# Transformer layer: multi-head attention, layer norms and gated low-rank feed-forward

A Trainium2 kernel in raw Bass, and a series of changes to it. Each change is traced through the code, then its result is given.

The kernel runs 32 batches of a transformer layer, each as eight head pairs, and each of its five engines has its own instruction stream; after some setup, the four compute engines run a first batch, a loop of middle batches, a last batch and a drain. The tensor engine computes scores for the current pair, transposes the probabilities of the pair before, and multiplies by V two pairs behind; the previous batch's output projection and feed-forward are interleaved on `bank_a` and `bank_b`. Float32 operands of the large projections are split into a float32r high part, written by the scalar engine, and a low part, written by the vector engine. The vector engine also takes row maxima, reciprocals and layer-norm statistics, GpSimd scales the probabilities, and the two share the layer-norm arithmetic. Counting semaphores are the only order between engines; in the batch bodies nearly every wait computes its count from the batch `i` or the running pair number `g = PAIRS * i + p`.

## The inputs

The reference program's inputs, by name, type and shape:

~~~text
L0_attn_x: float32 [32, 256, 128]
L0_attn_W_Q: float32 [16, 64, 128]
L0_attn_b_Q: float32 [16, 64]
L0_attn_W_K: float32 [16, 64, 128]
L0_attn_b_K: float32 [16, 64]
L0_attn_W_V: float32 [16, 64, 128]
L0_attn_b_V: float32 [16, 64]
L0_attn_W_O: float32 [16, 128, 64]
L0_attn_b_O: float32 [128]
L0_ffn_weight: float32 [128, 128]
L0_ffn_gate_w: float32 [8, 128]
L0_ffn_lora_U: float32 [8, 16, 128]
L0_ffn_lora_V: float32 [8, 128, 16]
~~~

## The kernel

This version passes the check below.

~~~python
import concourse.bass as bass
from concourse import mybir
from contextlib import ExitStack
F32 = mybir.dt.float32
F32R = mybir.dt.float32r
ALU = mybir.AluOpType
ACT = mybir.ActivationFunctionType
AX = mybir.AxisListType
B, T, D = 32, 256, 128
H, DH = 16, 64
E, R = 8, 16
P = 128
NT = T // P
PAIRS = H * DH // P
HALF = H * DH // 2
TG = E * R + E
EPS = 1e-5
SCORE_SCALE = DH ** -0.5
LORA_SCALE = 1.0 / R
FIRST_X = 4
B_Q, B_K, B_V, B_O = 0, PAIRS, 2 * PAIRS, 3 * PAIRS
F_W, F_TG, F_V = 0, D, D + TG
FIRST, MIDDLE, LAST, DRAIN = range(4)
def after(engine, sem, count):
    if not (isinstance(count, int) and count <= 0):
        engine.wait_ge(sem, count)
def transformer_layer(nc, x, w_q, w_k, w_v, w_o, biases, ffn_w, out):
    ctx = ExitStack()
    with ctx:
        def sb(name, shape, dt=F32):
            return ctx.enter_context(nc.sbuf_tensor(name, shape, dt))
        def bank(name):
            return ctx.enter_context(nc.psum_tensor(name, [P, 512], F32))
        def sem(name):
            return ctx.enter_context(nc.semaphore(name))
        stage = {n: sb(f"stage_{n}", [P, H * DH]) for n in "qkvo"}
        w_hi = {n: sb(f"w{n}_hi", [P, H * DH], F32R) for n in "qkvo"}
        w_lo = {n: sb(f"w{n}_lo", [P, H * DH], F32R) for n in "qkvo"}
        bias = sb("bias", [P, 3 * PAIRS + 1])
        ffn = sb("ffn", [P, D + TG + D])
        ident = sb("ident", [P, P])
        neg_half = sb("neg_half", [P, NT])
        x_all = sb("x_all", [P, B * NT * D])
        xn = sb("xn", [P, NT * D])
        xt_hi = sb("xt_hi", [P, T], F32R)
        xt_lo = sb("xt_lo", [P, T], F32R)
        q_hi = [sb(f"q_hi{n}", [P, T], F32R) for n in range(2)]
        q_lo = [sb(f"q_lo{n}", [P, T], F32R) for n in range(2)]
        k_hi = [sb(f"k_hi{n}", [P, T], F32R) for n in range(2)]
        k_lo = [sb(f"k_lo{n}", [P, T], F32R) for n in range(2)]
        v_sb = sb("v_sb", [P, NT, H * DH])
        probs = [[sb(f"probs{n}{h}", [P, NT, T]) for h in range(2)] for n in range(2)]
        probs_t = [[sb(f"probs_t{n}{h}", [P, NT, T]) for h in range(2)] for n in range(2)]
        neg_max = [[sb(f"neg_max{n}{h}", [P, NT]) for h in range(2)] for n in range(2)]
        row_sum = [[sb(f"row_sum{n}{h}", [P, NT]) for h in range(2)] for n in range(2)]
        inv_sum = [[sb(f"inv_sum{n}{h}", [P, NT]) for h in range(2)] for n in range(2)]
        o_hi = sb("o_hi", [P, PAIRS, T], F32R)
        o_lo = sb("o_lo", [P, PAIRS, T], F32R)
        yt = sb("yt", [P, T])
        y = sb("y", [P, NT * D])
        x1 = sb("x1", [P, NT * D])
        x1n = sb("x1n", [P, NT * D])
        x1t = sb("x1t", [P, T])
        tg = sb("tg", [P, NT, TG])
        gate_neg_max = sb("gate_neg_max", [P, NT])
        gate_exp = sb("gate_exp", [P, NT, E])
        gate_sum = sb("gate_sum", [P, NT])
        gate_inv = sb("gate_inv", [P, NT])
        gate = sb("gate", [P, NT, E])
        u = sb("u", [P, NT * E * R])
        ut = sb("ut", [P, T])
        z = sb("z", [P, NT * D])
        out_sb = sb("out_sb", [P, NT * D])
        stats = [sb(f"stats{n}", [P, NT, 6]) for n in range(4)]
        stats_seen = sb("stats_seen", [P, 1])
        mean_var = [sb(f"mean_var{n}", [P, NT, 2]) for n in range(4)]
        var_eps = [sb(f"var_eps{n}", [P, NT]) for n in range(4)]
        rstd = [sb(f"rstd{n}", [P, NT]) for n in range(4)]
        scores_ps = [[bank(f"scores{n}{h}") for h in range(2)] for n in range(2)]
        probs_t_ps = [bank(f"probs_t_ps{h}") for h in range(2)]
        bank_a = bank("bank_a")
        bank_b = bank("bank_b")
        x_loaded = [sem(f"x_loaded{n}") for n in range(2)]
        w_loaded = {n: sem(f"w_loaded_{n}") for n in "qkvo"}
        bias_loaded = sem("bias_loaded")
        ffn_loaded = sem("ffn_loaded")
        zeroed = sem("zeroed")
        constants_ready = sem("constants_ready")
        bias_scaled = sem("bias_scaled")
        w_hi_ready = {n: sem(f"w_hi_ready_{n}") for n in "qkvo"}
        w_lo_ready = {n: sem(f"w_lo_ready_{n}") for n in "qkvo"}
        ffn_scaled = sem("ffn_scaled")
        qk_projected = sem("qk_projected")
        qk_hi_ready = sem("qk_hi_ready")
        qk_lo_ready = sem("qk_lo_ready")
        o_projected = sem("o_projected")
        o_hi_ready = sem("o_hi_ready")
        o_lo_ready = sem("o_lo_ready")
        probs_t_copied = [sem(f"probs_t_copied{h}") for h in range(2)]
        scores_ready = sem("scores_ready")
        max_ready = sem("max_ready")
        exp_ready = sem("exp_ready")
        inv_ready = sem("inv_ready")
        probs_ready = sem("probs_ready")
        probs_transposed = sem("probs_transposed")
        xn_centred = sem("xn_centred")
        xn_ready = sem("xn_ready")
        x_transposed = sem("x_transposed")
        xt_hi_ready = sem("xt_hi_ready")
        xt_lo_ready = sem("xt_lo_ready")
        v_projected = sem("v_projected")
        v_copied_act = sem("v_copied_act")
        v_copied_dve = sem("v_copied_dve")
        yt_projected = sem("yt_projected")
        yt_ready = sem("yt_ready")
        y_transposed = sem("y_transposed")
        y_copied = sem("y_copied")
        y_normed = sem("y_normed")
        x1_ready = sem("x1_ready")
        x1n_ready = sem("x1n_ready")
        x1_transposed = sem("x1_transposed")
        x1t_ready = sem("x1t_ready")
        tg_projected = sem("tg_projected")
        tg_copied = sem("tg_copied")
        gate_max_ready = sem("gate_max_ready")
        gate_exp_ready = sem("gate_exp_ready")
        gate_inv_ready = sem("gate_inv_ready")
        gate_ready = sem("gate_ready")
        u_ready = sem("u_ready")
        u_transposed = sem("u_transposed")
        ut_ready = sem("ut_ready")
        z_projected = sem("z_projected")
        z_copied = sem("z_copied")
        z_centred = sem("z_centred")
        z_normed = sem("z_normed")
        out_ready = sem("out_ready")
        out_stored = sem("out_stored")
        stats_ready = [sem(f"stats_ready{n}") for n in range(4)]
        mean_var_ready = [sem(f"mean_var_ready{n}") for n in range(4)]
        var_eps_ready = [sem(f"var_eps_ready{n}") for n in range(4)]
        rstd_ready = [sem(f"rstd_ready{n}") for n in range(4)]
        LN_X, LN_Y, LN_X1, LN_Z = range(4)
        def tile(buffer, j):
            return buffer[:, j * P:(j + 1) * P]
        def x_tiles(b):
            return x_all[:, bass.ds(b * (NT * D), NT * D)]
        def head_rows(h):
            return slice(h * DH, (h + 1) * DH)
        def pair_cols(pair):
            return slice(pair * P, (pair + 1) * P)
        def has_scores(mode):
            return mode != DRAIN
        def has_trailing(p, mode, lag):
            return p < lag if mode == DRAIN else not (mode == FIRST and p < lag)
        def has_next_qk(p, mode):
            return mode != DRAIN and (p + 2 < PAIRS or mode != LAST)
        def has_next(mode):
            return mode in (FIRST, MIDDLE)
        def has_previous(mode):
            return mode != FIRST
        def run(engine, body):
            body(0, FIRST)
            with engine.Fori(1, B - 1) as i:
                body(i, MIDDLE)
            body(B - 1, LAST)
            body(B, DRAIN)
        block = ctx.enter_context(nc.Block())
        @block.sync
        def _(sp):
            x_v = x.rearrange("b (p j) d -> p b (j d)", j=NT)
            out_v = out.rearrange("b (p j) d -> p b (j d)", j=NT)
            x_sb = x_all[:, :].rearrange("p (b n) -> p b n", b=B)
            sp.dma_start(x_sb[:, 0:FIRST_X, :], x_v[:, 0:FIRST_X, :]).then_inc(x_loaded[0], 16)
            sp.dma_start(stage["q"][:, :], w_q).then_inc(w_loaded["q"], 16)
            sp.dma_start(stage["k"][:, :], w_k).then_inc(w_loaded["k"], 16)
            sp.dma_start(bias[:, :], biases).then_inc(bias_loaded, 16)
            sp.dma_start(stage["v"][:, :], w_v).then_inc(w_loaded["v"], 16)
            sp.dma_start(stage["o"][:, :], w_o).then_inc(w_loaded["o"], 16)
            sp.dma_start(ffn[:, :], ffn_w).then_inc(ffn_loaded, 16)
            sp.dma_start(x_sb[:, FIRST_X:B, :], x_v[:, FIRST_X:B, :]).then_inc(x_loaded[1], 16)
            with sp.Fori(0, B) as b:
                sp.wait_ge(out_ready, b + 1)
                sp.dma_start(out_v[:, bass.ds(b, 1), :].rearrange("p b n -> p (b n)"),
                             out_sb[:, :]).then_inc(out_stored, 16)
            sp.wait_ge(out_stored, 16 * B)
        @block.tensor
        def _(pe):
            def project_qk(pair):
                for n, w in enumerate("qk"):
                    dst = bank_a[:, n * T:(n + 1) * T]
                    cols = pair_cols(pair)
                    nc.tensor.matmul(dst, w_hi[w][:, cols], xt_hi[:, :], start=True, stop=False)
                    nc.tensor.matmul(dst, w_hi[w][:, cols], xt_lo[:, :], start=False, stop=False)
                    last = nc.tensor.matmul(dst, w_lo[w][:, cols], xt_hi[:, :], start=False, stop=True)
                last.then_inc(qk_projected, 1)
            def transpose_tiles(dst, src):
                for j in range(NT):
                    last = nc.tensor.transpose(tile(dst, j), tile(src, j), ident[:, :])
                return last
            def project_v(dst, j, half):
                cols = slice(half * HALF, (half + 1) * HALF)
                nc.tensor.matmul(dst[:, :], tile(xt_hi, j), w_hi["v"][:, cols], start=True, stop=False)
                nc.tensor.matmul(dst[:, :], tile(xt_hi, j), w_lo["v"][:, cols], start=False, stop=False)
                nc.tensor.matmul(dst[:, :], tile(xt_lo, j), w_hi["v"][:, cols], start=False,
                                 stop=True).then_inc(v_projected, 1)
            pe.wait_ge(constants_ready, 1)
            pe.wait_ge(xn_ready, 1)
            transpose_tiles(bank_a, xn).then_inc(x_transposed, 1)
            pe.wait_ge(w_lo_ready["q"], 1)
            pe.wait_ge(w_lo_ready["k"], 1)
            for pair in range(2):
                if pair == 0:
                    pe.wait_ge(xt_lo_ready, 1)
                else:
                    pe.wait_ge(qk_lo_ready, 1)
                project_qk(pair)
            pe.wait_ge(w_lo_ready["v"], 1)
            pe.wait_ge(w_lo_ready["o"], 1)
            pe.wait_ge(ffn_scaled, 1)
            def body(i, mode):
                for p in range(PAIRS):
                    g = PAIRS * i + p
                    par = p % 2
                    last_pair = min(p + 1, PAIRS - 1) if mode == LAST else p + 1
                    bank_a_free = (qk_lo_ready, PAIRS * i + last_pair + 1)
                    if mode == DRAIN:
                        bank_a_free = (z_copied, B - 1)
                    bank_b_free = (o_lo_ready, g - 2)
                    if mode == DRAIN:
                        bank_b_free = (o_lo_ready, PAIRS * B + min(p - 2, 0))
                    if has_scores(mode):
                        after(pe, qk_lo_ready, g + 1)
                        after(pe, exp_ready, 2 * (g - 1))
                        for j in range(NT):
                            for n, (a, b) in enumerate(((q_hi, k_hi), (q_hi, k_lo), (q_lo, k_hi))):
                                for h in range(2):
                                    last = nc.tensor.matmul(
                                        scores_ps[par][h][:, j * T:(j + 1) * T],
                                        tile(a[par], j)[head_rows(h), :], b[par][head_rows(h), :],
                                        start=(n == 0), stop=(n == 2))
                                    if j == NT - 1 and n == 2:
                                        last.then_inc(scores_ready, 1)
                    if p == 0 and has_scores(mode):
                        pe.wait_ge(*bank_a_free)
                        project_v(bank_a, 0, 0)
                        bank_a_free = (v_copied_act, 2 * i + 1)
                    if p == 2 and has_previous(mode):
                        pe.wait_ge(*bank_a_free)
                        pe.wait_ge(o_lo_ready, PAIRS * i)
                        for pair in range(PAIRS):
                            cols = pair_cols(pair)
                            for n, (w, o) in enumerate(((w_hi, o_hi), (w_hi, o_lo), (w_lo, o_hi))):
                                last = nc.tensor.matmul(
                                    bank_a[:, 0:T], w["o"][:, cols], o[:, pair, :],
                                    start=(pair == 0 and n == 0), stop=(pair == PAIRS - 1 and n == 2))
                        last.then_inc(yt_projected, 1)
                        bank_a_free = (yt_ready, i)
                    if p == 3 and has_scores(mode):
                        pe.wait_ge(*bank_a_free)
                        project_v(bank_a, 1, 1)
                        bank_a_free = (v_copied_act, 2 * i + 2)
                    if p == 5 and has_previous(mode):
                        pe.wait_ge(*bank_a_free)
                        pe.wait_ge(x1n_ready, i)
                        transpose_tiles(bank_a, x1n).then_inc(x1_transposed, 1)
                        bank_a_free = (x1t_ready, i)
                    if p == 6 and has_next(mode):
                        pe.wait_ge(*bank_a_free)
                        pe.wait_ge(xn_ready, i + 2)
                        transpose_tiles(bank_a, xn).then_inc(x_transposed, 1)
                        bank_a_free = (xt_lo_ready, i + 2)
                    if p == 7 and has_previous(mode):
                        pe.wait_ge(*bank_a_free)
                        pe.wait_ge(ut_ready, i)
                        for j in range(NT):
                            nc.tensor.matmul(tile(bank_a, j), tile(x1t, j), ffn[:, F_W:F_W + D],
                                             start=True, stop=False)
                            last = nc.tensor.matmul(tile(bank_a, j), tile(ut, j), ffn[:, F_V:F_V + D],
                                                    start=False, stop=True)
                        last.then_inc(z_projected, 1)
                        bank_a_free = (z_copied, i)
                    if has_trailing(p, mode, 1):
                        for h in range(2):
                            pe.wait_ge(probs_ready, 2 * (g - 1) + h + 1)
                            after(pe, probs_t_copied[h], g - 1)
                            for j in range(NT):
                                for s in range(NT):
                                    last = nc.tensor.transpose(
                                        probs_t_ps[h][:, s * T + j * P:s * T + (j + 1) * P],
                                        probs[1 - par][h][:, j, s * P:(s + 1) * P], ident[:, :])
                            last.then_inc(probs_transposed, 1)
                    if p == 0 and has_scores(mode):
                        after(pe, *bank_b_free)
                        project_v(bank_b, 1, 0)
                        bank_b_free = (v_copied_dve, 2 * i + 1)
                    if p == 2 and has_scores(mode):
                        after(pe, *bank_b_free)
                        project_v(bank_b, 0, 1)
                        bank_b_free = (v_copied_dve, 2 * i + 2)
                    if p == 3 and has_previous(mode):
                        pe.wait_ge(*bank_b_free)
                        pe.wait_ge(yt_ready, i)
                        transpose_tiles(bank_b, yt).then_inc(y_transposed, 1)
                        bank_b_free = (y_copied, i)
                    if p == 5 and has_previous(mode):
                        pe.wait_ge(*bank_b_free)
                        pe.wait_ge(x1t_ready, i)
                        for j in range(NT):
                            last = nc.tensor.matmul(bank_b[:, j * TG:(j + 1) * TG], tile(x1t, j),
                                                    ffn[:, F_TG:F_TG + TG], start=True, stop=True)
                        last.then_inc(tg_projected, 1)
                        bank_b_free = (tg_copied, i)
                    if p == 6 and has_previous(mode):
                        pe.wait_ge(*bank_b_free)
                        pe.wait_ge(u_ready, i)
                        transpose_tiles(bank_b, u).then_inc(u_transposed, 1)
                        bank_b_free = (ut_ready, i)
                    if has_next_qk(p, mode):
                        if p == PAIRS - 2:
                            pe.wait_ge(xt_lo_ready, i + 2)
                        pe.wait_ge(*bank_a_free)
                        project_qk((p + 2) % PAIRS)
                    if has_trailing(p, mode, 2):
                        pair = (p - 2) % PAIRS
                        for h in range(2):
                            pe.wait_ge(probs_t_copied[h], g - 1)
                        after(pe, *bank_b_free)
                        if p == 2:
                            pe.wait_ge(v_copied_act, 2 * i + 1)
                            pe.wait_ge(v_copied_dve, 2 * i + 1)
                        if p == 6:
                            pe.wait_ge(v_copied_act, 2 * i + 2)
                            pe.wait_ge(v_copied_dve, 2 * i + 2)
                        for s in range(NT):
                            for h in range(2):
                                last = nc.tensor.matmul(
                                    bank_b[head_rows(h), 0:T],
                                    v_sb[:, s, pair * P + h * DH:pair * P + (h + 1) * DH],
                                    probs_t[par][h][:, s, :], start=(s == 0), stop=(s == NT - 1))
                        last.then_inc(o_projected, 1)
            run(pe, body)
        @block.scalar
        def _(act):
            def qk_hi(pair, par, g):
                act.wait_ge(qk_projected, g + 1)
                nc.scalar.activation(q_hi[par][:, :], bank_a[:, 0:T], ACT.Identity,
                                     bias=bias[:, B_Q + pair:B_Q + pair + 1])
                nc.scalar.activation(k_hi[par][:, :], bank_a[:, T:2 * T], ACT.Identity,
                                     bias=bias[:, B_K + pair:B_K + pair + 1]).then_inc(qk_hi_ready, 1)
            act.wait_ge(bias_loaded, 16)
            nc.scalar.mul(bias[:, B_Q:B_Q + PAIRS], bias[:, B_Q:B_Q + PAIRS],
                          SCORE_SCALE).then_inc(bias_scaled, 1)
            for n in "qk":
                act.wait_ge(w_loaded[n], 16)
                nc.scalar.mul(w_hi[n][:, :], stage[n][:, :],
                              SCORE_SCALE if n == "q" else 1.0).then_inc(w_hi_ready[n], 1)
            act.wait_ge(x_transposed, 1)
            nc.scalar.copy(xt_hi[:, :], bank_a[:, 0:T]).then_inc(xt_hi_ready, 1)
            for n in "vo":
                act.wait_ge(w_loaded[n], 16)
                nc.scalar.copy(w_hi[n][:, :], stage[n][:, :]).then_inc(w_hi_ready[n], 1)
            act.wait_ge(ffn_loaded, 16)
            nc.scalar.mul(ffn[:, F_V:F_V + D], ffn[:, F_V:F_V + D], LORA_SCALE).then_inc(ffn_scaled, 1)
            act.wait_ge(bias_scaled, 1)
            for pair in range(2):
                qk_hi(pair, pair, pair)
            def body(i, mode):
                for p in range(PAIRS):
                    g = PAIRS * i + p
                    par = p % 2
                    def exponentials(h):
                        act.wait_ge(max_ready, 2 * g + h + 1)
                        after(act, probs_transposed, 2 * (g - 2) + h + 1)
                        for j in range(NT):
                            last = nc.scalar.activation(
                                probs[par][h][:, j, :], scores_ps[par][h][:, j * T:(j + 1) * T],
                                ACT.Exp, bias=neg_max[par][h][:, j:j + 1],
                                accum_out=row_sum[par][h][:, j:j + 1])
                        last.then_inc(exp_ready, 1)
                    if has_trailing(p, mode, 3):
                        pair = (p - 3) % PAIRS
                        act.wait_ge(o_projected, g - 2)
                        nc.scalar.activation(o_hi[:, pair, :], bank_b[:, 0:T], ACT.Identity,
                                             bias=bias[:, B_V + pair:B_V + pair + 1]
                                             ).then_inc(o_hi_ready, 1)
                    if p == 6 and has_next(mode):
                        act.wait_ge(x_transposed, i + 2)
                        nc.scalar.copy(xt_hi[:, :], bank_a[:, 0:T]).then_inc(xt_hi_ready, 1)
                    if has_scores(mode):
                        exponentials(0)
                    if p == 0 and has_scores(mode):
                        act.wait_ge(v_projected, 4 * i + 1)
                        nc.scalar.copy(v_sb[:, 0, 0:HALF], bank_a[:, :]).then_inc(v_copied_act, 1)
                    if p == 2 and has_previous(mode):
                        if has_scores(mode):
                            exponentials(1)
                        act.wait_ge(yt_projected, i)
                        nc.scalar.activation(yt[:, :], bank_a[:, 0:T], ACT.Identity,
                                             bias=bias[:, B_O:B_O + 1]).then_inc(yt_ready, 1)
                    if p == 3 and has_scores(mode):
                        act.wait_ge(v_projected, 4 * i + 4)
                        nc.scalar.copy(v_sb[:, 1, HALF:2 * HALF], bank_a[:, :]).then_inc(v_copied_act, 1)
                    if p == 5 and has_previous(mode):
                        act.wait_ge(x1_transposed, i)
                        nc.scalar.copy(x1t[:, :], bank_a[:, 0:T]).then_inc(x1t_ready, 1)
                    if has_trailing(p, mode, 1):
                        act.wait_ge(probs_transposed, 2 * (g - 1) + 1)
                        after(act, o_projected, g - 2)
                        nc.scalar.copy(probs_t[1 - par][0][:, :, :].rearrange("p s q -> p (s q)"),
                                       probs_t_ps[0][:, :]).then_inc(probs_t_copied[0], 1)
                    if p == 6 and has_previous(mode):
                        act.wait_ge(u_transposed, i)
                        nc.scalar.copy(ut[:, :], bank_b[:, 0:T]).then_inc(ut_ready, 1)
                    if has_scores(mode) and not (p == 2 and has_previous(mode)):
                        exponentials(1)
                    if p == 5 and has_previous(mode):
                        act.wait_ge(gate_max_ready, i)
                        for j in range(NT):
                            last = nc.scalar.activation(gate_exp[:, j, :], tg[:, j, E * R:TG], ACT.Exp,
                                                        bias=gate_neg_max[:, j:j + 1],
                                                        accum_out=gate_sum[:, j:j + 1])
                        last.then_inc(gate_exp_ready, 1)
                    if has_next_qk(p, mode):
                        qk_hi((p + 2) % PAIRS, par, g + 2)
            run(act, body)
        @block.vector
        def _(dve):
            def f32(ap):
                return ap.bitcast(F32)
            def qk_lo(pair, par, g):
                dve.wait_ge(qk_hi_ready, g + 1)
                nc.vector.scalar_tensor_tensor(q_lo[par][:, :], bank_a[:, 0:T],
                                               bias[:, B_Q + pair:B_Q + pair + 1],
                                               f32(q_hi[par][:, :]), ALU.add, ALU.subtract)
                nc.vector.scalar_tensor_tensor(k_lo[par][:, :], bank_a[:, T:2 * T],
                                               bias[:, B_K + pair:B_K + pair + 1],
                                               f32(k_hi[par][:, :]), ALU.add, ALU.subtract
                                               ).then_inc(qk_lo_ready, 1)
            def ln_stats(ln, src, count):
                for j in range(NT):
                    last = nc.vector.bn_stats(stats[ln][:, j, :], tile(src, j))
                last.then_inc(stats_ready[ln], 1)
                dve.wait_ge(stats_ready[ln], count)
                nc.vector.tensor_copy(stats_seen[:, :], stats[ln][:, NT - 1, 0:1])
                for j in range(NT):
                    last = nc.vector.bn_aggr(mean_var[ln][:, j, :], stats[ln][:, j, :])
                last.then_inc(mean_var_ready[ln], 1)
                dve.wait_ge(mean_var_ready[ln], count)
                nc.vector.tensor_scalar(var_eps[ln][:, :], mean_var[ln][:, :, 1], EPS, None,
                                        ALU.add).then_inc(var_eps_ready[ln], 1)
            def ln_apply(ln, dst, src):
                for j in range(NT):
                    last = nc.vector.tensor_scalar(tile(dst, j), tile(src, j), mean_var[ln][:, j, 0:1],
                                                   rstd[ln][:, j:j + 1], ALU.subtract, ALU.mult)
                return last
            dve.wait_ge(x_loaded[0], 16)
            ln_stats(LN_X, x_all[:, 0:NT * D], 1)
            for n in "qk":
                dve.wait_ge(w_hi_ready[n], 1)
                nc.vector.scalar_tensor_tensor(w_lo[n][:, :], stage[n][:, :],
                                               SCORE_SCALE if n == "q" else 1.0, f32(w_hi[n][:, :]),
                                               ALU.mult, ALU.subtract).then_inc(w_lo_ready[n], 1)
            dve.wait_ge(xt_hi_ready, 1)
            nc.vector.tensor_tensor(xt_lo[:, :], bank_a[:, 0:T], f32(xt_hi[:, :]),
                                    ALU.subtract).then_inc(xt_lo_ready, 1)
            for n in "vo":
                dve.wait_ge(w_hi_ready[n], 1)
                nc.vector.tensor_tensor(w_lo[n][:, :], stage[n][:, :], f32(w_hi[n][:, :]),
                                        ALU.subtract).then_inc(w_lo_ready[n], 1)
            for pair in range(2):
                qk_lo(pair, pair, pair)
            def body(i, mode):
                for p in range(PAIRS):
                    g = PAIRS * i + p
                    par = p % 2
                    if has_trailing(p, mode, 3):
                        pair = (p - 3) % PAIRS
                        dve.wait_ge(o_hi_ready, g - 2)
                        nc.vector.scalar_tensor_tensor(o_lo[:, pair, :], bank_b[:, 0:T],
                                                       bias[:, B_V + pair:B_V + pair + 1],
                                                       f32(o_hi[:, pair, :]), ALU.add, ALU.subtract
                                                       ).then_inc(o_lo_ready, 1)
                    if p == 4 and has_previous(mode):
                        dve.wait_ge(rstd_ready[LN_Y], i)
                        ln_apply(LN_Y, y, y).then_inc(y_normed, 1)
                        dve.wait_ge(y_normed, i)
                        nc.vector.tensor_tensor(x1[:, :], y[:, :], x_tiles(i - 1),
                                                ALU.add).then_inc(x1_ready, 1)
                    if p == 5 and has_previous(mode):
                        dve.wait_ge(rstd_ready[LN_X1], i)
                        ln_apply(LN_X1, x1n, x1).then_inc(x1n_ready, 1)
                    if p == 6 and has_previous(mode):
                        dve.wait_ge(gate_exp_ready, i)
                        nc.vector.reciprocal(gate_inv[:, :], gate_sum[:, :]).then_inc(gate_inv_ready, 1)
                        dve.wait_ge(gate_inv_ready, i)
                        for j in range(NT):
                            last = nc.vector.tensor_scalar(gate[:, j, :], gate_exp[:, j, :],
                                                           gate_inv[:, j:j + 1], None, ALU.mult)
                        last.then_inc(gate_ready, 1)
                        dve.wait_ge(gate_ready, i)
                        for j in range(NT):
                            last = nc.vector.tensor_tensor(
                                tile(u, j).rearrange("p (e r) -> p e r", e=E),
                                tg[:, j, 0:E * R].rearrange("p (e r) -> p e r", e=E),
                                gate[:, j, :].unsqueeze(2).to_broadcast([P, E, R]), ALU.mult)
                        last.then_inc(u_ready, 1)
                    if has_scores(mode):
                        for h in range(2):
                            dve.wait_ge(scores_ready, 2 * g + h + 1)
                            nc.vector.tensor_reduce(
                                neg_max[par][h][:, :],
                                scores_ps[par][h][:, :].rearrange("p (j s) -> p j s", j=NT),
                                AX.X, ALU.max, negate=True).then_inc(max_ready, 1)
                    if p == 1 and has_next(mode):
                        if mode == MIDDLE:
                            dve.wait_ge(x_loaded[1], 16)
                        ln_stats(LN_X, x_tiles(i + 1), i + 2)
                    if p == 4 and has_previous(mode):
                        dve.wait_ge(x1_ready, i)
                        ln_stats(LN_X1, x1, i)
                    if p == 6 and has_next(mode):
                        dve.wait_ge(xt_hi_ready, i + 2)
                        nc.vector.tensor_tensor(xt_lo[:, :], bank_a[:, 0:T], f32(xt_hi[:, :]),
                                                ALU.subtract).then_inc(xt_lo_ready, 1)
                    if p == 7 and has_previous(mode):
                        dve.wait_ge(z_projected, i)
                        nc.vector.tensor_copy(z[:, :], bank_a[:, 0:T]).then_inc(z_copied, 1)
                    if has_trailing(p, mode, 1):
                        dve.wait_ge(probs_transposed, 2 * (g - 1) + 2)
                        after(dve, o_projected, g - 2)
                        nc.vector.tensor_copy(probs_t[1 - par][1][:, :, :].rearrange("p s q -> p (s q)"),
                                              probs_t_ps[1][:, :]).then_inc(probs_t_copied[1], 1)
                    if p == 0 and has_scores(mode):
                        dve.wait_ge(v_projected, 4 * i + 2)
                        nc.vector.tensor_copy(v_sb[:, 1, 0:HALF], bank_b[:, :]).then_inc(v_copied_dve, 1)
                    if p == 2 and has_scores(mode):
                        dve.wait_ge(v_projected, 4 * i + 3)
                        nc.vector.tensor_copy(v_sb[:, 0, HALF:2 * HALF],
                                              bank_b[:, :]).then_inc(v_copied_dve, 1)
                    if p == 3 and has_previous(mode):
                        dve.wait_ge(y_transposed, i)
                        nc.vector.tensor_copy(y[:, :], bank_b[:, 0:T]).then_inc(y_copied, 1)
                        dve.wait_ge(y_copied, i)
                        ln_stats(LN_Y, y, i)
                    if p == 5 and has_previous(mode):
                        dve.wait_ge(tg_projected, i)
                        nc.vector.tensor_copy(tg[:, :, :].rearrange("p j n -> p (j n)"),
                                              bank_b[:, 0:NT * TG]).then_inc(tg_copied, 1)
                        dve.wait_ge(tg_copied, i)
                        nc.vector.tensor_reduce(gate_neg_max[:, :], tg[:, :, E * R:TG], AX.X, ALU.max,
                                                negate=True).then_inc(gate_max_ready, 1)
                    if has_scores(mode):
                        for h in range(2):
                            dve.wait_ge(exp_ready, 2 * g + h + 1)
                            nc.vector.reciprocal(inv_sum[par][h][:, :],
                                                 row_sum[par][h][:, :]).then_inc(inv_ready, 1)
                    if p == 7 and has_previous(mode):
                        dve.wait_ge(z_copied, i)
                        ln_stats(LN_Z, z, i)
                    if has_next_qk(p, mode):
                        qk_lo((p + 2) % PAIRS, par, g + 2)
            run(dve, body)
        @block.gpsimd
        def _(pool):
            def per_tile(column):
                return column.unsqueeze(2).to_broadcast([P, NT, D])
            def tiles(ap):
                return ap.rearrange("p (j d) -> p j d", j=NT)
            def ln_rstd(ln, count):
                pool.wait_ge(var_eps_ready[ln], count)
                nc.gpsimd.tensor_tensor(rstd[ln][:, :], var_eps[ln][:, :], neg_half[:, :],
                                        ALU.pow).then_inc(rstd_ready[ln], 1)
            def norm_x(b):
                ln_rstd(LN_X, b + 1)
                nc.gpsimd.tensor_tensor(tiles(xn[:, :]), tiles(x_tiles(b)),
                                        per_tile(mean_var[LN_X][:, :, 0]),
                                        ALU.subtract).then_inc(xn_centred, 1)
                pool.wait_ge(rstd_ready[LN_X], b + 1)
                pool.wait_ge(xn_centred, b + 1)
                nc.gpsimd.tensor_tensor(tiles(xn[:, :]), tiles(xn[:, :]), per_tile(rstd[LN_X][:, :]),
                                        ALU.mult).then_inc(xn_ready, 1)
            nc.gpsimd.memset(neg_half[:, :], -0.5)
            nc.gpsimd.memset(ident[:, :], 0.0).then_inc(zeroed, 1)
            pool.wait_ge(zeroed, 1)
            nc.gpsimd.affine_select(out=ident[:, :], in_=ident[:, :], compare_op=ALU.not_equal, fill=1.0,
                                    base=0, pattern=[[-1, P]], channel_multiplier=1
                                    ).then_inc(constants_ready, 1)
            pool.wait_ge(constants_ready, 1)
            norm_x(0)
            def body(i, mode):
                for p in range(PAIRS):
                    g = PAIRS * i + p
                    par = p % 2
                    def scale_probs(h):
                        pool.wait_ge(inv_ready, 2 * g + h + 1)
                        nc.gpsimd.tensor_tensor(
                            probs[par][h][:, :, :], probs[par][h][:, :, :],
                            inv_sum[par][h][:, :].unsqueeze(2).to_broadcast([P, NT, T]),
                            ALU.mult).then_inc(probs_ready, 1)
                    if has_scores(mode):
                        scale_probs(0)
                    if p == 3 and has_previous(mode):
                        ln_rstd(LN_Y, i)
                    if p == 4 and has_previous(mode):
                        ln_rstd(LN_X1, i)
                    if has_scores(mode):
                        scale_probs(1)
                    if p == 1 and has_next(mode):
                        norm_x(i + 1)
                    if p == 7 and has_previous(mode):
                        ln_rstd(LN_Z, i)
                        nc.gpsimd.tensor_tensor(tiles(z[:, :]), tiles(z[:, :]),
                                                per_tile(mean_var[LN_Z][:, :, 0]),
                                                ALU.subtract).then_inc(z_centred, 1)
                        pool.wait_ge(rstd_ready[LN_Z], i)
                        pool.wait_ge(z_centred, i)
                        nc.gpsimd.tensor_tensor(tiles(z[:, :]), tiles(z[:, :]), per_tile(rstd[LN_Z][:, :]),
                                                ALU.mult).then_inc(z_normed, 1)
                        pool.wait_ge(z_normed, i)
                        after(pool, out_stored, 16 * (i - 1))
                        nc.gpsimd.tensor_tensor(out_sb[:, :], z[:, :], x1[:, :],
                                                ALU.add).then_inc(out_ready, 1)
            run(pool, body)
def kernel(L0_attn_x, L0_attn_W_Q, L0_attn_b_Q, L0_attn_W_K, L0_attn_b_K, L0_attn_W_V, L0_attn_b_V,
           L0_attn_W_O, L0_attn_b_O, L0_ffn_weight, L0_ffn_gate_w, L0_ffn_lora_U, L0_ffn_lora_V):
    import numpy as np
    import concourse.bacc as bacc
    from concourse import mybir as mb
    from concourse.bass_utils import run_bass_kernel_spmd
    def head_weight(w):
        return np.asarray(w).reshape(H * DH, D).T
    def head_bias(b):
        return np.asarray(b).reshape(PAIRS, P).T
    laid_out = {
        "x": np.asarray(L0_attn_x),
        "w_q": head_weight(L0_attn_W_Q),
        "w_k": head_weight(L0_attn_W_K),
        "w_v": head_weight(L0_attn_W_V),
        "w_o": np.asarray(L0_attn_W_O).transpose(0, 2, 1).reshape(PAIRS, P, D).transpose(1, 0, 2)
                 .reshape(P, PAIRS * D),
        "biases": np.concatenate([head_bias(L0_attn_b_Q), head_bias(L0_attn_b_K),
                                  head_bias(L0_attn_b_V), np.asarray(L0_attn_b_O).reshape(D, 1)], axis=1),
        "ffn_w": np.concatenate([np.asarray(L0_ffn_weight).T,
                                 np.asarray(L0_ffn_lora_U).reshape(E * R, D).T,
                                 np.asarray(L0_ffn_gate_w).T,
                                 np.asarray(L0_ffn_lora_V).transpose(0, 2, 1).reshape(E * R, D)], axis=1),
    }
    nc = bacc.Bacc("TRN2", target_bir_lowering=False, num_devices=1)
    arrays, args = {}, []
    for name, a in laid_out.items():
        a = np.ascontiguousarray(a)
        arrays[f"in_{name}"] = a
        args.append(nc.dram_tensor(f"in_{name}", a.shape, mb.dt.from_np(a.dtype), kind="ExternalInput").ap())
    out = nc.dram_tensor("out", (B, T, D), mb.dt.float32, kind="ExternalOutput").ap()
    transformer_layer(nc, *args, out)
    return run_bass_kernel_spmd(nc, [arrays], core_ids=[0]).results[0]["out"]
~~~

## The check

Each version is built for the chip and then run in the instruction-level simulator with its race detector on. The run must end, and the outputs must be finite and agree with the reference within bounds. A version can fail by a data race (a PSUM bank conflict among them), a semaphore race, a deadlock, NaN or inf, wrong values, a read of memory that it has not written, or a refusal by the build. The simulator fills memory that was never written with NaN and refuses most reads of bytes that still belong to an earlier tile.

## Change 1, to the kernel above

~~~diff
--- before.py
+++ after.py
@@ -82,8 +82,7 @@
         bank_b = bank("bank_b")
         x_loaded = [sem(f"x_loaded{n}") for n in range(2)]
         w_loaded = {n: sem(f"w_loaded_{n}") for n in "qkvo"}
-        bias_loaded = sem("bias_loaded")
-        ffn_loaded = sem("ffn_loaded")
+        small_loaded = sem("small_loaded")
         zeroed = sem("zeroed")
         constants_ready = sem("constants_ready")
         bias_scaled = sem("bias_scaled")
@@ -173,10 +172,10 @@
             sp.dma_start(x_sb[:, 0:FIRST_X, :], x_v[:, 0:FIRST_X, :]).then_inc(x_loaded[0], 16)
             sp.dma_start(stage["q"][:, :], w_q).then_inc(w_loaded["q"], 16)
             sp.dma_start(stage["k"][:, :], w_k).then_inc(w_loaded["k"], 16)
-            sp.dma_start(bias[:, :], biases).then_inc(bias_loaded, 16)
+            sp.dma_start(bias[:, :], biases).then_inc(small_loaded, 16)
             sp.dma_start(stage["v"][:, :], w_v).then_inc(w_loaded["v"], 16)
             sp.dma_start(stage["o"][:, :], w_o).then_inc(w_loaded["o"], 16)
-            sp.dma_start(ffn[:, :], ffn_w).then_inc(ffn_loaded, 16)
+            sp.dma_start(ffn[:, :], ffn_w).then_inc(small_loaded, 16)
             sp.dma_start(x_sb[:, FIRST_X:B, :], x_v[:, FIRST_X:B, :]).then_inc(x_loaded[1], 16)
             with sp.Fori(0, B) as b:
                 sp.wait_ge(out_ready, b + 1)
@@ -347,7 +346,7 @@
                                      bias=bias[:, B_Q + pair:B_Q + pair + 1])
                 nc.scalar.activation(k_hi[par][:, :], bank_a[:, T:2 * T], ACT.Identity,
                                      bias=bias[:, B_K + pair:B_K + pair + 1]).then_inc(qk_hi_ready, 1)
-            act.wait_ge(bias_loaded, 16)
+            act.wait_ge(small_loaded, 16)
             nc.scalar.mul(bias[:, B_Q:B_Q + PAIRS], bias[:, B_Q:B_Q + PAIRS],
                           SCORE_SCALE).then_inc(bias_scaled, 1)
             for n in "qk":
@@ -359,7 +358,7 @@
             for n in "vo":
                 act.wait_ge(w_loaded[n], 16)
                 nc.scalar.copy(w_hi[n][:, :], stage[n][:, :]).then_inc(w_hi_ready[n], 1)
-            act.wait_ge(ffn_loaded, 16)
+            act.wait_ge(small_loaded, 32)
             nc.scalar.mul(ffn[:, F_V:F_V + D], ffn[:, F_V:F_V + D], LORA_SCALE).then_inc(ffn_scaled, 1)
             act.wait_ge(bias_scaled, 1)
             for pair in range(2):
~~~

The change replaces `bias_loaded` and `ffn_loaded` with one semaphore, `small_loaded`, which both loads increment by 16 and on which the scalar engine waits for 16 before scaling `bias` and for 32 before scaling `ffn`. Two things are to be checked: whether `small_loaded` at 16 proves that all of `bias` has landed, and whether `small_loaded` at 32 proves that all of `ffn` has landed.

`sp.dma_start(bias[:, :], biases)` and `sp.dma_start(ffn[:, :], ffn_w)` stand in one run of loads on the sync engine, with two weight loads and no wait between them, so both can be in flight. Each spans 128 partitions. The Trainium skill's page "DMA: Bandwidth & Descriptors" says that such a transfer is spread over 16 DMA engines, that each engine adds 1 when its own share has landed, and that nothing orders the engines against each other.

A count of 16 can therefore be 12 shares of `bias` and 4 of `ffn`. `act.wait_ge(small_loaded, 16)` then passes while four shares of 8 partitions each, 32 partitions of `bias`, are still to land. The scalar multiply reads them too early, and a share landing after it leaves unscaled values behind.

The two loads add 16 + 16 = 32 in all. `act.wait_ge(small_loaded, 32)` needs every share of both, so `ffn` is whole there. The wait for 16 is the fault: either load's increments can satisfy it, which is a semaphore race.

Verdict: it fails with a semaphore race.

Result: the version failed with a semaphore race.

~~~text
SemaphoreRace: Activation (I-1345) waits for semaphore $106 small_loaded >= 16, which can be met by SP (I-55) (incremented it to 16) and also by SP (I-58) (incremented it to 32): on hardware the wait may pass after either.
~~~

## Change 2, to the kernel above

~~~diff
--- before.py
+++ after.py
@@ -228,6 +228,15 @@
                     bank_b_free = (o_lo_ready, g - 2)
                     if mode == DRAIN:
                         bank_b_free = (o_lo_ready, PAIRS * B + min(p - 2, 0))
+                    def transpose_probs(h):
+                        pe.wait_ge(probs_ready, 2 * (g - 1) + h + 1)
+                        after(pe, probs_t_copied[h], g - 1)
+                        for j in range(NT):
+                            for s in range(NT):
+                                last = nc.tensor.transpose(
+                                    probs_t_ps[h][:, s * T + j * P:s * T + (j + 1) * P],
+                                    probs[1 - par][h][:, j, s * P:(s + 1) * P], ident[:, :])
+                        last.then_inc(probs_transposed, 1)
                     if has_scores(mode):
                         after(pe, qk_lo_ready, g + 1)
                         after(pe, exp_ready, 2 * (g - 1))
@@ -246,8 +255,10 @@
                         bank_a_free = (v_copied_act, 2 * i + 1)
                     if p == 2 and has_previous(mode):
                         pe.wait_ge(*bank_a_free)
-                        pe.wait_ge(o_lo_ready, PAIRS * i)
+                        pe.wait_ge(o_lo_ready, PAIRS * i - 1)
                         for pair in range(PAIRS):
+                            if pair == PAIRS - 1:
+                                pe.wait_ge(o_lo_ready, PAIRS * i)
                             cols = pair_cols(pair)
                             for n, (w, o) in enumerate(((w_hi, o_hi), (w_hi, o_lo), (w_lo, o_hi))):
                                 last = nc.tensor.matmul(
~~~

The change defines a helper `transpose_probs` and lets the output projection start at `PAIRS * i - 1` on `o_lo_ready`, waiting for `PAIRS * i` only before its last pair. Two things are to be checked: whether `o_lo_ready` at `PAIRS * i - 1` covers every slice of `o_hi` and `o_lo` read before the inner wait, and whether that wait can be met while the `bank_a` accumulation is open.

The vector engine adds one to `o_lo_ready` per pair; pair k of batch i-1 brings it to 8(i-1)+k+1. Its queue is strict FIFO (the Trainium skill, "PSUM — Partial Sum Buffer"), so 8i-1 means slices 0 to 6 of `o_lo` are written. Each of those steps first waited for `o_hi_ready` at the same count, so slices 0 to 6 of `o_hi` are written too. Before the inner wait `pair` runs from 0 to 6; slice 7 is read only after `pe.wait_ge(o_lo_ready, PAIRS * i)`.

Increment 8i is the vector engine's first step of pair 2. It needs the scalar engine's first step there, which waits for `o_projected` at g - 2 = 8i. The tensor engine issued that at the end of pair 1, before opening the group, and both steps read `bank_b`. In the drain, `p < lag` still admits pair 2.

`bank_a` stays untouched meanwhile: the scalar engine next reads it after `yt_projected`. Only pair 0 with `n == 0` carries `start`, so pair 7 adds to the kept sum. `transpose_probs` is never called.

Verdict: it passes the check.

Result: the version passed the check.

## Change 3, on top of change 2

~~~diff
--- before.py
+++ after.py
@@ -304,23 +304,18 @@
                         after(pe, *bank_b_free)
                         project_v(bank_b, 1, 0)
                         bank_b_free = (v_copied_dve, 2 * i + 1)
-                    if p == 2 and has_scores(mode):
-                        after(pe, *bank_b_free)
-                        project_v(bank_b, 0, 1)
-                        bank_b_free = (v_copied_dve, 2 * i + 2)
-                    if p == 3 and has_previous(mode):
+                    if p == 2 and has_previous(mode):
+                        if has_scores(mode):
+                            transpose_probs(1)
                         pe.wait_ge(*bank_b_free)
                         pe.wait_ge(yt_ready, i)
                         transpose_tiles(bank_b, yt).then_inc(y_transposed, 1)
                         bank_b_free = (y_copied, i)
-                    if p == 5 and has_previous(mode):
+                    if p == 4 and has_previous(mode):
                         pe.wait_ge(*bank_b_free)
-                        pe.wait_ge(x1t_ready, i)
-                        for j in range(NT):
-                            last = nc.tensor.matmul(bank_b[:, j * TG:(j + 1) * TG], tile(x1t, j),
-                                                    ffn[:, F_TG:F_TG + TG], start=True, stop=True)
-                        last.then_inc(tg_projected, 1)
-                        bank_b_free = (tg_copied, i)
+                        pe.wait_ge(x1n_ready, i)
+                        transpose_tiles(bank_b, x1n).then_inc(x1_transposed, 1)
+                        bank_b_free = (x1t_ready, i)
                     if p == 6 and has_previous(mode):
                         pe.wait_ge(*bank_b_free)
                         pe.wait_ge(u_ready, i)
@@ -331,6 +326,8 @@
                             pe.wait_ge(xt_lo_ready, i + 2)
                         pe.wait_ge(*bank_a_free)
                         project_qk((p + 2) % PAIRS)
+                    if has_trailing(p, mode, 1) and not (p == 2 and has_previous(mode)):
+                        transpose_probs(1)
                     if has_trailing(p, mode, 2):
                         pair = (p - 2) % PAIRS
                         for h in range(2):
@@ -422,6 +419,8 @@
                     if p == 6 and has_previous(mode):
                         act.wait_ge(u_transposed, i)
                         nc.scalar.copy(ut[:, :], bank_b[:, 0:T]).then_inc(ut_ready, 1)
+                    if has_next_qk(p, mode):
+                        qk_hi((p + 2) % PAIRS, par, g + 2)
                     if has_scores(mode) and not (p == 2 and has_previous(mode)):
                         exponentials(1)
                     if p == 5 and has_previous(mode):
@@ -431,8 +430,6 @@
                                                         bias=gate_neg_max[:, j:j + 1],
                                                         accum_out=gate_sum[:, j:j + 1])
                         last.then_inc(gate_exp_ready, 1)
-                    if has_next_qk(p, mode):
-                        qk_hi((p + 2) % PAIRS, par, g + 2)
             run(act, body)
         @block.vector
         def _(dve):
@@ -484,14 +481,19 @@
                 for p in range(PAIRS):
                     g = PAIRS * i + p
                     par = p % 2
-                    if has_trailing(p, mode, 3):
-                        pair = (p - 3) % PAIRS
-                        dve.wait_ge(o_hi_ready, g - 2)
-                        nc.vector.scalar_tensor_tensor(o_lo[:, pair, :], bank_b[:, 0:T],
-                                                       bias[:, B_V + pair:B_V + pair + 1],
-                                                       f32(o_hi[:, pair, :]), ALU.add, ALU.subtract
-                                                       ).then_inc(o_lo_ready, 1)
-                    if p == 4 and has_previous(mode):
+                    def row_max(h):
+                        dve.wait_ge(scores_ready, 2 * g + h + 1)
+                        nc.vector.tensor_reduce(
+                            neg_max[par][h][:, :],
+                            scores_ps[par][h][:, :].rearrange("p (j s) -> p j s", j=NT),
+                            AX.X, ALU.max, negate=True).then_inc(max_ready, 1)
+                    def invert_sum(h, g, par):
+                        dve.wait_ge(exp_ready, 2 * g + h + 1)
+                        nc.vector.reciprocal(inv_sum[par][h][:, :],
+                                             row_sum[par][h][:, :]).then_inc(inv_ready, 1)
+                    if has_trailing(p, mode, 1):
+                        invert_sum(1, g - 1, 1 - par)
+                    if p == 3 and has_previous(mode):
                         dve.wait_ge(rstd_ready[LN_Y], i)
                         ln_apply(LN_Y, y, y).then_inc(y_normed, 1)
                         dve.wait_ge(y_normed, i)
~~~

The change moves tensor-engine work on `bank_b` between pairs, adds calls of `transpose_probs(1)`, issues `qk_hi` earlier, and rewrites the start of the vector body around `row_max` and `invert_sum`. Two things are to be checked: whether every wait on `o_lo_ready` has increments that meet it, with `o_lo` written, and whether `v_projected` reaches each count that the copies into `v_sb` wait for.

The diff takes out the vector block ending in `).then_inc(o_lo_ready, 1)`, the only increment, so `bank_b_free = (o_lo_ready, g - 2)` asks for 1 in pair 3 of a count that stays 0. It also takes out `project_v(bank_b, 0, 1)`, leaving three increments of `v_projected` a batch. In pair 2 the vector engine waits for 3; the third is issued in pair 3 behind `qk_lo_ready` at 5, which the vector engine gives only after that wait. Both places fail, from pair 2 on.

Pair 1 comes first. In pair 0 the loop over `h`, still in place, writes `inv_sum[0][0]` and `inv_sum[0][1]`. At the top of pair 1 `invert_sum(1, g - 1, 1 - par)` is `invert_sum(1, 0, 0)` and writes `inv_sum[0][1]` again. Between the writes the vector engine waits for `qk_hi_ready` at 3 and `exp_ready` at 2, both reached without the first write.

No wait orders the two writes: a data race. The quotient is the same, but the extra increment makes `inv_ready` 3, releasing `scale_probs(0)` of pair 1 before `inv_sum[1][0]` is written.

Verdict: it fails with a data race.

Result: the version failed with a data race.

~~~text
RaceCondition: Single-core race (core 0)
WRITE(inv_sum01) without proper synchronization with prior op WRITE(inv_sum01) which is DVE instruction #20, but this WRITE is only synchronized with DVE instructions through #17.
Prior Instruction I-2051 : DVE Reciprocal wait:S[exp_ready]>=2 out=[dt.float32@inv_sum01_set:[[2, 128], [1, 2]]] in=[dt.float32@row_sum01_set:[[2, 128], [1, 2]]]  update:S[inv_ready]++1
Current Instruction I-2056 : DVE Reciprocal wait:S[exp_ready]>=2 out=[dt.float32@inv_sum01_set:[[2, 128], [1, 2]]] in=[dt.float32@row_sum01_set:[[2, 128], [1, 2]]]  update:S[inv_ready]++1
Prior Instruction Traceback:
  File
~~~

## Change 4, to the kernel above

~~~diff
--- before.py
+++ after.py
@@ -377,6 +377,11 @@
                                 ACT.Exp, bias=neg_max[par][h][:, j:j + 1],
                                 accum_out=row_sum[par][h][:, j:j + 1])
                         last.then_inc(exp_ready, 1)
+                    if has_trailing(p, mode, 2):
+                        act.wait_ge(probs_transposed, 2 * (g - 2) + 1)
+                        after(act, o_projected, g - 3)
+                        nc.scalar.copy(probs_t[par][0][:, :, :].rearrange("p s q -> p (s q)"),
+                                       probs_t_ps[0][:, :]).then_inc(probs_t_copied[0], 1)
                     if has_trailing(p, mode, 3):
                         pair = (p - 3) % PAIRS
                         act.wait_ge(o_projected, g - 2)
@@ -386,8 +391,6 @@
                     if p == 6 and has_next(mode):
                         act.wait_ge(x_transposed, i + 2)
                         nc.scalar.copy(xt_hi[:, :], bank_a[:, 0:T]).then_inc(xt_hi_ready, 1)
-                    if has_scores(mode):
-                        exponentials(0)
                     if p == 0 and has_scores(mode):
                         act.wait_ge(v_projected, 4 * i + 1)
                         nc.scalar.copy(v_sb[:, 0, 0:HALF], bank_a[:, :]).then_inc(v_copied_act, 1)
~~~

The change adds to the scalar body a lag-two copy of `probs_t_ps[0]` into `probs_t[par][0]` and takes out the call `exponentials(0)` ahead of the `v_sb` copy. Two things are to be checked: whether `exp_ready` counts both heads of every pair, with head 0 of `probs` and `row_sum` written, and whether `probs_t_copied[0]` advances once for each pair's transposed head 0.

`exponentials(h)` is what writes `probs[par][h]`, fills `row_sum[par][h]` through `accum_out`, and adds one to `exp_ready`. With the call for head 0 gone, only `exponentials(1)` remains, so `exp_ready` rises by one a pair where its waiters count two. In pair 0 the scalar engine runs head 1 and brings it to 1. The vector engine's loop, at h = 0, waits for `2 * g + h + 1` = 1, passes, and takes the reciprocal of `row_sum[0][0]`. That tensor was never written, so the read meets uninitialised memory.

The second place is also broken, but later. The lag-one copy stays, so `probs_t_copied[0]` becomes 1 in pair 1. In pair 2 the lag-two copy repeats pair 0 and makes it 2, and the lag-one copy of pair 1 makes it 3. In pair 3 the tensor engine asks for g - 1 = 2 before overwriting `probs_t_ps[0]`, which the repeat already meets. The lag-two copy first runs in pair 2; the read of `row_sum[0][0]` is in pair 0 and is met first.

Verdict: it reads memory that it has not written, or goes out of bounds.

Result: the version read memory that it had not written, or went out of bounds.

~~~text
RuntimeError: Attempt to read data for sbuf tensor row_sum00 (id: 47) accessed memory that's uninitialized
~~~

## Change 5, to the kernel above

~~~diff
--- before.py
+++ after.py
@@ -411,6 +411,8 @@
                     if p == 6 and has_previous(mode):
                         act.wait_ge(u_transposed, i)
                         nc.scalar.copy(ut[:, :], bank_b[:, 0:T]).then_inc(ut_ready, 1)
+                    if has_next_qk(p, mode):
+                        qk_hi((p + 2) % PAIRS, par, g + 2)
                     if has_scores(mode) and not (p == 2 and has_previous(mode)):
                         exponentials(1)
                     if p == 5 and has_previous(mode):
@@ -420,8 +422,6 @@
                                                         bias=gate_neg_max[:, j:j + 1],
                                                         accum_out=gate_sum[:, j:j + 1])
                         last.then_inc(gate_exp_ready, 1)
-                    if has_next_qk(p, mode):
-                        qk_hi((p + 2) % PAIRS, par, g + 2)
             run(act, body)
         @block.vector
         def _(dve):
@@ -473,14 +473,19 @@
                 for p in range(PAIRS):
                     g = PAIRS * i + p
                     par = p % 2
-                    if has_trailing(p, mode, 3):
-                        pair = (p - 3) % PAIRS
-                        dve.wait_ge(o_hi_ready, g - 2)
-                        nc.vector.scalar_tensor_tensor(o_lo[:, pair, :], bank_b[:, 0:T],
-                                                       bias[:, B_V + pair:B_V + pair + 1],
-                                                       f32(o_hi[:, pair, :]), ALU.add, ALU.subtract
-                                                       ).then_inc(o_lo_ready, 1)
-                    if p == 4 and has_previous(mode):
+                    def row_max(h):
+                        dve.wait_ge(scores_ready, 2 * g + h + 1)
+                        nc.vector.tensor_reduce(
+                            neg_max[par][h][:, :],
+                            scores_ps[par][h][:, :].rearrange("p (j s) -> p j s", j=NT),
+                            AX.X, ALU.max, negate=True).then_inc(max_ready, 1)
+                    def invert_sum(h, g, par):
+                        dve.wait_ge(exp_ready, 2 * g + h + 1)
+                        nc.vector.reciprocal(inv_sum[par][h][:, :],
+                                             row_sum[par][h][:, :]).then_inc(inv_ready, 1)
+                    if has_trailing(p, mode, 1):
+                        invert_sum(1, g - 1, 1 - par)
+                    if p == 3 and has_previous(mode):
                         dve.wait_ge(rstd_ready[LN_Y], i)
                         ln_apply(LN_Y, y, y).then_inc(y_normed, 1)
                         dve.wait_ge(y_normed, i)
~~~

The change issues `qk_hi` before `exponentials(1)` and, in the vector body, puts `row_max`, `invert_sum` and a lagged `invert_sum` call where the `o_lo` step stood, and moves the `LN_Y` apply to `p == 3`. Two things are to be checked: whether each `inv_ready` count implies that the `inv_sum` it guards is written, and whether every wait on `o_lo_ready` has increments that meet it.

The vector body still has, near its end, the loop that waits for `exp_ready` at `2 * g + h + 1` and writes `inv_sum[par][h]`. In pair 0 it writes `inv_sum[0][0]` and `inv_sum[0][1]`, taking `inv_ready` to 2. At the top of pair 1 the new call is `invert_sum(1, 0, 0)`: it waits for `exp_ready` at 2 and writes `inv_sum[0][1]` a second time.

Between these writes the vector engine waits for `qk_hi_ready` at 3 and `exp_ready` at 2. The first follows from `qk_projected`, the second from `max_ready`; neither needs the first reciprocal to be finished. No wait orders the two writes, which is a data race. Both store the same quotient, yet `inv_ready` becomes 3, and `scale_probs(0)` of pair 1 waits for exactly 3, so it can read `inv_sum[1][0]` before it is written.

The block with `).then_inc(o_lo_ready, 1)`, its only increment, is taken out. In pair 3 the tensor engine's `after(pe, *bank_b_free)` asks for g - 2 = 1 and would never pass. That is a second fault; pair 1 is reached before it.

Verdict: it fails with a data race.

Result: the version failed with a data race.

~~~text
RaceCondition: Single-core race (core 0)
WRITE(inv_sum01) without proper synchronization with prior op WRITE(inv_sum01) which is DVE instruction #20, but this WRITE is only synchronized with DVE instructions through #17.
Prior Instruction I-1917 : DVE Reciprocal wait:S[exp_ready]>=2 out=[dt.float32@inv_sum01_set:[[2, 128], [1, 2]]] in=[dt.float32@row_sum01_set:[[2, 128], [1, 2]]]  update:S[inv_ready]++1
Current Instruction I-1922 : DVE Reciprocal wait:S[exp_ready]>=2 out=[dt.float32@inv_sum01_set:[[2, 128], [1, 2]]] in=[dt.float32@row_sum01_set:[[2, 128], [1, 2]]]  update:S[inv_ready]++1
Prior Instruction Traceback:
  File
~~~

## Change 6, to the kernel above

~~~diff
--- before.py
+++ after.py
@@ -473,13 +473,18 @@
                 for p in range(PAIRS):
                     g = PAIRS * i + p
                     par = p % 2
-                    if has_trailing(p, mode, 3):
-                        pair = (p - 3) % PAIRS
-                        dve.wait_ge(o_hi_ready, g - 2)
-                        nc.vector.scalar_tensor_tensor(o_lo[:, pair, :], bank_b[:, 0:T],
-                                                       bias[:, B_V + pair:B_V + pair + 1],
-                                                       f32(o_hi[:, pair, :]), ALU.add, ALU.subtract
-                                                       ).then_inc(o_lo_ready, 1)
+                    def row_max(h):
+                        dve.wait_ge(scores_ready, 2 * g + h + 1)
+                        nc.vector.tensor_reduce(
+                            neg_max[par][h][:, :],
+                            scores_ps[par][h][:, :].rearrange("p (j s) -> p j s", j=NT),
+                            AX.X, ALU.max, negate=True).then_inc(max_ready, 1)
+                    def invert_sum(h, g, par):
+                        dve.wait_ge(exp_ready, 2 * g + h + 1)
+                        nc.vector.reciprocal(inv_sum[par][h][:, :],
+                                             row_sum[par][h][:, :]).then_inc(inv_ready, 1)
+                    if has_trailing(p, mode, 1):
+                        invert_sum(1, g - 1, 1 - par)
                     if p == 4 and has_previous(mode):
                         dve.wait_ge(rstd_ready[LN_Y], i)
                         ln_apply(LN_Y, y, y).then_inc(y_normed, 1)
@@ -505,12 +510,23 @@
                                 gate[:, j, :].unsqueeze(2).to_broadcast([P, E, R]), ALU.mult)
                         last.then_inc(u_ready, 1)
                     if has_scores(mode):
-                        for h in range(2):
-                            dve.wait_ge(scores_ready, 2 * g + h + 1)
-                            nc.vector.tensor_reduce(
-                                neg_max[par][h][:, :],
-                                scores_ps[par][h][:, :].rearrange("p (j s) -> p j s", j=NT),
-                                AX.X, ALU.max, negate=True).then_inc(max_ready, 1)
+                        row_max(0)
+                    if p == 6 and has_next(mode):
+                        dve.wait_ge(xt_hi_ready, i + 2)
+                        nc.vector.tensor_tensor(xt_lo[:, :], bank_a[:, 0:T], f32(xt_hi[:, :]),
+                                                ALU.subtract).then_inc(xt_lo_ready, 1)
+                    if p == 7 and has_previous(mode):
+                        dve.wait_ge(z_projected, i)
+                        nc.vector.tensor_copy(z[:, :], bank_a[:, 0:T]).then_inc(z_copied, 1)
+                    if has_trailing(p, mode, 3):
+                        pair = (p - 3) % PAIRS
+                        dve.wait_ge(o_hi_ready, g - 2)
+                        nc.vector.scalar_tensor_tensor(o_lo[:, pair, :], bank_b[:, 0:T],
+                                                       bias[:, B_V + pair:B_V + pair + 1],
+                                                       f32(o_hi[:, pair, :]), ALU.add, ALU.subtract
+                                                       ).then_inc(o_lo_ready, 1)
+                    if has_scores(mode):
+                        row_max(1)
                     if p == 1 and has_next(mode):
                         if mode == MIDDLE:
                             dve.wait_ge(x_loaded[1], 16)
~~~

The change splits the row maxima into `row_max(0)` and `row_max(1)`, places `xt_lo`, `z` and `o_lo` steps between them, and adds a lagged `invert_sum` call at the top of the vector body. Two things are to be checked: whether each `inv_ready` count implies that the `inv_sum` it guards is written, and whether `xt_lo_ready` and `z_copied` advance once per batch as their waits assume.

The loop over `exp_ready` near the end of the vector body is kept. In pair 0 it writes `inv_sum[0][1]` and brings `inv_ready` to 2, which releases GpSimd's `scale_probs(1)` to read that tensor. At the top of pair 1 `invert_sum(1, g - 1, 1 - par)` becomes `invert_sum(1, 0, 0)` and overwrites it. Before that write the vector engine waits for `qk_hi_ready` at 3 and `exp_ready` at 2; in pair 0 neither chain passes through `probs_ready`, so GpSimd may still be reading. The loop's own next write, in pair 2, waits for `exp_ready` at 6, behind `probs_transposed` and `probs_ready` at 2.

So the write races with the read. The value rewritten is equal, but `inv_ready` reaches 3 early and `scale_probs(0)` of pair 1 can read `inv_sum[1][0]` unwritten.

The `xt_lo` and `z` steps are added while the old ones remain, so each runs twice in every batch that has it. `xt_lo_ready` goes from 1 to 3 in batch 0, where one step to 2 is assumed, and from batch 1 on `z_copied` gains two a batch. That second fault begins in pair 6, after the race of pair 1.

Verdict: it fails with a data race.

Result: the version failed with a data race.

~~~text
RaceCondition: Single-core race (core 0)
WRITE(inv_sum01) without proper synchronization with prior op READ(inv_sum01) which is Pool instruction #13, but this WRITE is only synchronized with Pool instructions through #11.
Prior Instruction I-2661 :  PL TensorTensor wait:S[inv_ready]>=2 out=[dt.float32@probs01_set:[[512, 128], [1, 512]]] in=[dt.float32@probs01_set:[[512, 128], [1, 512]], dt.float32@inv_sum01_set:[[2, 128], [1, 2], [0, 256]]] op=AluOpType.mult  update:S[probs_ready]++1
Current Instruction I-1922 : DVE Reciprocal wait:S[exp_ready]>=2 out=[dt.float32@inv_sum01_set:[[2, 128], [1, 2]]] in=[dt.float32@row_sum01_set:[[2, 128], [1, 2]]]  update:S[inv_ready]++1
~~~
